# A change to a kernel

A Trainium2 kernel in raw Bass. Each change is traced through the code before it is run; then its result is given, and at the end why.

## The inputs

From the reference program:

~~~python
kernel_name = 'mk_flamingo_gated_d2_seqx_r4_afc3c6'
~~~

The reference program's inputs, by name, type and shape:

~~~text
x: float32 [32, 100, 256]
ctx_768: float32 [32, 361, 192]
mask_BxS2_bk0: bool [32, 361]
g_xattn: float32 [2]
g_ffn: float32 [2]
L0_xattn_Wq: float32 [256, 512]
L0_xattn_Wk: float32 [192, 512]
L0_xattn_Wv: float32 [192, 512]
L0_xattn_Wo: float32 [512, 256]
L0_xattn_bo: float32 [256]
L0_ffn_moe_router: float32 [256, 8]
L0_ffn_moe_w13: float32 [8, 256, 1024]
L0_ffn_moe_w2: float32 [8, 512, 256]
L1_xattn_ln_x_g: float32 [192]
L1_xattn_ln_x_b: float32 [192]
L1_xattn_ln_l_g: float32 [256]
L1_xattn_ln_l_b: float32 [256]
L1_xattn_qn_g: float32 [64]
L1_xattn_kn_g: float32 [64]
L1_xattn_Wq: float32 [256, 256]
L1_xattn_Wkv: float32 [512, 192]
L1_xattn_Wlkv: float32 [512, 256]
L1_xattn_Wo: float32 [256, 256]
L1_xattn_bo: float32 [256]
L1_ffn_Wg: float32 [16, 256]
L1_ffn_W1: float32 [16, 256, 256]
L1_ffn_b1: float32 [16, 256]
L1_ffn_W2: float32 [16, 256, 256]
L1_ffn_b2: float32 [16, 256]
L1_ffn_W3: float32 [16, 256, 256]
L1_ffn_b3: float32 [16, 256]
~~~

## The kernel

This version passes the check below. Parts that the changes do not touch are left out, as marked.

~~~python
import math
from contextlib import ExitStack
import numpy as np
import concourse.bass as bass
from concourse import mybir
F32 = mybir.dt.float32
F32R = mybir.dt.float32r
I32 = mybir.dt.int32
U32 = mybir.dt.uint32
U8 = mybir.dt.uint8
ALU = mybir.AluOpType
ACT = mybir.ActivationFunctionType
AX = mybir.AxisListType.X
B, N, D = 32, 100, 256
S, C = 361, 192
TOKENS = B * N
P = 128
# ... lines 18 to 32 left out
E1, TOP1, F1 = 16, 4, 256
# ... lines 34 to 40 left out
NT0, NT1 = most_tiles(E0, TOP0), most_tiles(E1, TOP1)
class Count:
    def __init__(self, sem):
        self.sem, self.n = sem, 0
# ... lines 45 to 48 left out
def build(nc, a, out):
    top = ExitStack()
    dram = {}
    dram["table0"] = nc.dram_tensor("table0", (E0 * REGION + (NT0 + 3) * P, 2), I32, kind="Internal").ap()
# ... lines 53 to 57 left out
        def sb(name, shape, dt=F32):
            return stack.enter_context(nc.sbuf_tensor(name, list(shape), dt))
        def ps(name, shape):
            return stack.enter_context(nc.psum_tensor(name, list(shape), F32))
        def sem(name):
            return stack.enter_context(nc.semaphore(name))
        return sb, ps, sem
    with top:
        sb, ps, sem = maker(top)
        c = dict(
# ... lines 68 to 70 left out
            token=sb("token", [N, 1], I32), base=sb("base", [P, E1]),
            region=sb("region", [P, E1]), upto_at=-(-nc.sbuf_base // 32) * 32, upto=sb("upto", [P, E1, E1]), tile=sb("tile", [P, 1]), landed=sb("landed", [P, 1]),
            expert_at=-(-nc.sbuf_base // 32) * 32, expert_w=sb("expert_w", [P, 3 * E0 * 2 * F0]),
            dead_at=-(-nc.sbuf_base // 32) * 32, wq1=sb("wq1", [P, 2, I1]), wkv1=sb("wkv1", [CK, 2, 2 * I1]), wlkv1=sb("wlkv1", [P, 2, 2 * I1]),
            wo1=sb("wo1", [P, 2, D]), wr1=sb("wr1", [P, 2, E1]), bo1=sb("bo1", [N, D]),
            dead_end=nc.sbuf_base, cx_g=sb("cx_g", [CK, 2]), cx_b=sb("cx_b", [CK, 2]), lt_g=sb("lt_g", [P, 2]), lt_b=sb("lt_b", [P, 2]),
# ... lines 77 to 83 stand in the diff
        c["wk0"] = c["expert_w"][:, 0:2 * I0].rearrange("p (k n) -> p k n", k=2)
        c["wv0"] = c["expert_w"][:, 2 * I0:4 * I0].rearrange("p (k n) -> p k n", k=2)
        c["empty"] = c["expert_w"][:, 4 * I0:4 * I0 + 2 * SPARE].bitcast(I32).rearrange("p (r c) -> p r c", c=2)
        at_empty = 4 * I0 + 2 * SPARE + D
        c["empty_rows"] = c["expert_w"][:, at_empty:at_empty + 2 * ROW].rearrange("p (t c) -> p t c", t=2)
        c["zero"] = c["expert_w"][:, 4 * I0 + 2 * SPARE:4 * I0 + 2 * SPARE + D]
        first = ExitStack()
        with first:
            sb, ps, sem = maker(first)
            c.update(high_at=nc.sbuf_base, w13_high=sem("w13_high"), w13_low=sem("w13_low"))
            slab = sb("slab", [P, E0 * 4 * F0])
            c["w13_hi"] = nc.alloc_sbuf_tensor_at("w13_hi", [P, E0, 2, 2 * F0], F32R, offset=c["high_at"])
            only_attention = ExitStack()
            with only_attention:
                sb, ps, sem = maker(only_attention)
                c.update(wq0=sb("wq0", [P, 2, I0]), wo0=sb("wo0", [P, 4, D]),
                         wr0=sb("wr0", [P, 2, E0]), bo0=sb("bo0", [N, D]))
                setup(nc, maker, a, dram, c)
                attention0(nc, maker, a, dram, c)
            experts(nc, maker, a, dram, c, 0)
# ... lines 104 to 110 stand in the diff
    w = c["expert_w"]
    E, F = (E0, F0) if layer == 0 else (E1, F1)
    KF = F // P
    w13 = w[:, 0:E * 4 * F].rearrange("p (e k f) -> p e k f", e=E, k=2)
    w2 = w[:, E * 4 * F:E * 4 * F + E * KF * D].rearrange("p (e k d) -> p e k d", e=E, k=KF)
    return w13, w2
W0_LOADS, W1_LOADS = 2 * E0, 3 * E1
LATE_W2 = 6
PLANNED = 18
def load_experts0(s, a, c):
    w13, w2 = expert_views(c, 0)
    loaded = c["experts0_loaded"]
    for e in range(E0):
        s.dma_start(w13[:, e], a["L0_ffn_moe_w13"][e].rearrange("(k p) f -> p k f", p=P)).then_inc(loaded, 16)
        if e < E0 - LATE_W2:
            s.dma_start(w2[:, e], a["L0_ffn_moe_w2"][e].rearrange("(k p) d -> p k d", p=P)).then_inc(loaded, 16)
def load_late_w2(s, a, c):
    w13, w2 = expert_views(c, 0)
# ... lines 129 to 132 left out
def load_experts1(s, a, c):
    w13, w2 = expert_views(c, 1)
    loaded = c["experts1_loaded"]
    for e in range(E1):
        s.dma_start(w13[:, e, :, 0:F1], a["L1_ffn_W1T"][e].rearrange("(k p) f -> p k f", p=P)).then_inc(loaded, 16)
        s.dma_start(w13[:, e, :, F1:2 * F1], a["L1_ffn_W3T"][e].rearrange("(k p) f -> p k f", p=P)).then_inc(loaded, 16)
# ... lines 139 to 143 left out
def fill(s, dram, c):
    filled = c["filled"]
    t = dram["table0"]
    assert t.shape[0] % SPARE == 0
    blocks = t.shape[0] // SPARE
    full = t.rearrange("(b r) c -> b (r c)", r=SPARE)
    for block in range(0, blocks, P):
        m = min(P, blocks - block)
        s.dma_start(full[block:block + m], c["empty"][0:m].rearrange("p r c -> p (r c)")).then_inc(filled, 16)
    for row in range(TOKENS, TOKENS + SPARE, P):
        for n in ("xn0", "acc0", "acc1"):
            s.dma_start(dram[n][row:row + P], c["zero"]).then_inc(filled, 16)
    trailing = dram["rows1"][E1 * REGION:].rearrange("(t two p) c -> p t two c", two=2, p=P)
    for two in range(2):
        s.dma_start(trailing[:, :, two, :], c["empty_rows"][:, two, :].unsqueeze(1).to_broadcast([P, TRAILING // 2, ROW])).then_inc(filled, 16)
def fills(dram):
    return -(-(dram["table0"].shape[0] // SPARE) // P) + 6 + 2
def load_attention1(nc, s, a, c):
    loaded = c["w1_loaded"]
# ... lines 163 to 174 left out
def setup(nc, maker, a, dram, c):
    stack = ExitStack()
    with stack:
        sb, ps, sem = maker(stack)
# ... lines 179 to 181 left out
        with nc.Block() as block:
            @block.gpsimd
            def _(g):
# ... lines 185 to 208 left out
            def _(s):
                for n, src in (("wk0", "L0_xattn_Wk"), ("wv0", "L0_xattn_Wv")):
                    s.dma_start(c[n][:, 0, :], a[src][0:P]).then_inc(c["kv0_loaded"], 16)
                    s.dma_start(c[n][0:CR, 1, :], a[src][P:C]).then_inc(c["kv0_loaded"], 16)
                    s.dma_start(c[n][P - CR:P, 1, :], a[src][P:C]).then_inc(c["kv0_loaded"], 16)
            @block.vector
            def _(v):
# ... lines 216 to 221 left out
            def _(s):
                loaded = c["w0_loaded"]
# ... lines 224 to 239 left out
def router_tiles(sb, L):
    return dict(
        x1=sb("x1" + L, [N, 2, D]), xm=sb("xm" + L, [N, 2, D]),
        st1=sb("st1" + L, [N, 6]), mv1=sb("mv1" + L, [N, 2]), rstd1=sb("rstd1" + L, [N, 2]),
        xmT=sb("xmT" + L, [P, 2, N]), sc=sb("sc" + L, [N, 3, E1]),
        top_v=sb("top_v" + L, [N, 8]), top_i=sb("top_i" + L, [N, 8], U32), top_f=sb("top_f" + L, [N, TOP1]),
        hot=sb("hot" + L, [N, TOP1, E1]), hit=sb("hit" + L, [N, TOP1, E1]), chosen=sb("chosen" + L, [N, E1]),
        slot_of=sb("slot_of" + L, [N, E1]), pos_f=sb("pos_f" + L, [N, TOP1]), tmp=sb("tmp" + L, [N, 8]),
        pos=sb("pos" + L, [N, 2, TOP1], U32), slot=sb("slot" + L, [N, 2, TOP1, 2], I32),
    )
def bias_views(c):
    b2 = c["late"][:, 0:E1 * F1].rearrange("p (e f) -> p e f", e=E1)
    b13 = c["late"][:, E1 * F1:3 * E1 * F1].rearrange("p (e k f) -> p e k f", e=E1, k=2)
    return b2, b13
BIAS_LOADS = 5
def make_high(s, c, which):
    w13, w2 = expert_views(c, 0)
    w_hi = c["w13_hi"]
    for e in which:
        s.activation(w_hi[:, e], w13[:, e], ACT.Copy).then_inc(c["w13_high"], 1)
def make_low(v, c, which):
    w13, w2 = expert_views(c, 0)
    w_hi = c["w13_hi"]
    for e in which:
        v.wait_ge(c["w13_high"], e + 1)
        v.tensor_tensor(w13[:, e].bitcast(F32R), w13[:, e], w_hi[:, e].bitcast(F32), ALU.subtract).then_inc(c["w13_low"], 1)
def attention0(nc, maker, a, dram, c):
# ... lines 267 to 274 left out
    with stack:
        sb, ps, sem = maker(stack)
# ... lines 277 to 285 left out
        for name, shape, dt in (("wk_hi", (P, 2, I0), F32R), ("wk_lo", (P, 2, I0), F32R), ("wv_hi", (P, 2, I0), F32R),
# ... lines 287 to 289 left out
            views.append(nc.alloc_sbuf_tensor_at(name, list(shape), dt, offset=taken))
            taken += -(-4 * math.prod(shape[1:]) // 32) * 32
        assert taken <= c["high_at"] + 4 * 4 * E0 * F0
        wk_hi, wk_lo, wv_hi, wv_lo, cT, c_hi, c_lo, k_hi, vv, q_hi, prob = views
        k_lo = nc.alloc_sbuf_tensor_at("k_lo", [P, 2, pairs, SE], F32R, offset=c["late_w2_at"])
        q_lo = nc.alloc_sbuf_tensor_at("q_lo", [P, 2, pairs, N], F32R, offset=c["late_w2_at"] + 4 * 2 * pairs * SE)
        after = c["late_w2_at"] + 4 * 2 * pairs * (SE + N)
        wo_hi = nc.alloc_sbuf_tensor_at("wo_hi", [P, 4, D], F32R, offset=after)
        wo_lo = nc.alloc_sbuf_tensor_at("wo_lo", [P, 4, D], F32R, offset=after + 16 * D)
        o_lo = nc.alloc_sbuf_tensor_at("o_lo", [P, pairs, N], F32R, offset=after + 32 * D)
        assert 2 * pairs * (SE + N) + 8 * D + pairs * N <= LATE_W2 * 4 * D
        r = router_tiles(sb, "0")
        slot_w = r["slot"][:, :, :, 1].bitcast(F32)
        f, fi = sb("tilef0", [P, 3, E0]), sb("tilei0", [P, 2, E0], I32)
        ahead, past = sb("tileu0", [P, E0, E0]), sb("tilege0", [P, 2, E0])
# ... lines 305 to 311 stand in the diff
        xt_mm, k_mm, q_mm, v_mm = sem("xt_mm0"), sem("k_mm0"), sem("q_mm0"), sem("v_mm0")
        xt_out, k_out, q_out, v_out = sem("xt_out0"), sem("k_out0"), sem("q_out0"), sem("v_out0")
        c_high, c_low = sem("c_high"), sem("c_low")
        k_low, q_low, o_low = sem("k_low0"), sem("q_low0"), sem("o_low0")
        wo_split = sem("wo_split")
# ... lines 317 to 320 left out
        x1_done, ln1_dve, ln1_pool = sem("x1_done0"), sem("ln1_dve0"), sem("ln1_pool0")
# ... lines 322 to 326 left out
        with nc.Block() as block:
            @block.sync
            def _(s):
# ... lines 330 to 344 left out
                def store(b):
                    if b >= 1:
                        s.wait_ge(stored, 32 * b)
                    s.wait_ge(x1_done, b + 1)
                    s.dma_start(acc_b[b], r["x1"][:, b % 2, :]).then_inc(stored, 16)
                    s.wait_ge(ln1_dve, nth(LN, b, "done"))
                    s.dma_start(xn_b[b], r["xm"][:, b % 2, :]).then_inc(stored, 16)
# ... lines 352 to 357 left out
                for b in range(B):
# ... lines 359 to 364 left out
                    if b == 2:
                        load_attention1(nc, s, a, c)
                    if b == B - 4:
                        s.wait_ge(c["filled"], 16 * fills(dram))
                        load_experts0(s, a, c)
# ... lines 370 to 376 stand in the diff
                    before = uses.index((b, use)) - 2
                    if before < 0:
                        return
                    b0, last = uses[before]
                    if last == "xt":
# ... lines 382 to 406 left out
                def queries(b):
                    pq = bank(b, "q")
                    if b == 0:
                        t.wait_ge(c["w0_loaded"], 16 * W0_LOADED)
# ... lines 411 to 417 left out
                def vals(b, ch):
                    ph = bank(b, f"v{ch}")
                    t.wait_ge(c_low, b + 1)
                    if b == 0:
                        t.wait_ge(w_low, 2)
# ... lines 423 to 489 left out
                t.wait_ge(w_low, 1)
# ... lines 491 to 516 left out
                t.wait_ge(plan, PLANNED - 1)
                t.matmul(psY[0:1, 2 * P:3 * P], tf[:, 5:6], ident[:, :], start=True, stop=True)
                t.matmul(psY[0:1, 0:P], tf[:, 2:3], ident[:, :], start=True, stop=True)
                t.matmul(psY[0:1, P:2 * P], tf[:, 3:4], ident[:, :], start=True, stop=True).then_inc(plan, 1)
            @block.scalar
            def _(s):
                def x_transposed(b):
                    s.wait_ge(xt_mm, b + 1)
                    s.activation(xT[:, :, :], bank(b, "xt")[:, 0:2 * N].rearrange("p (k n) -> p k n", k=2), ACT.Copy).then_inc(xt_out, 1)
                def keys(b, m):
                    s.wait_ge(k_mm, 4 * b + m + 1)
                    s.activation(k_hi[:, b % 2, m, :], bank(b, f"k{m}")[:, 0:SE], ACT.Copy).then_inc(k_out, 1)
                def high(b):
# ... lines 530 to 532 left out
                    s.activation(c_hi[:, b % 2], cT[:, b % 2], ACT.Copy).then_inc(c_high, 1)
# ... lines 534 to 541 left out
                def values(b, p):
# ... lines 543 to 545 left out
                    s.activation(o_hi[:, p, :], psO[:, 0:N], ACT.Copy).then_inc(o_out, 1)
                def vals(b, ch):
                    s.wait_ge(v_mm, 3 * b + ch + 1)
                    s.activation(vv[:, b % 2, ch, :], bank(b, f"v{ch}")[0:CH, :], ACT.Copy).then_inc(v_out, 1)
                def y_transposed(b):
                    s.wait_ge(yt_mm, b + 1)
                    s.activation(r["xmT"][:, :, :], psY[:, 0:2 * N].rearrange("p (k n) -> p k n", k=2), ACT.Copy).then_inc(yt_out, 1)
# ... lines 553 to 557 left out
                s.wait_ge(c["w0_loaded"], 16 * W0_LOADED)
# ... lines 559 to 592 left out
            def _(v):
# ... lines 594 to 599 left out
                def norm(b):
                    v.wait_ge(ln_pool, nth(RS, b, "rstd"))
                    v.tensor_scalar(xn[:, b % 2, :], x[:, b % 2, :], mv[:, 0:1], rstd[:, 1:2], ALU.subtract, ALU.mult).then_inc(ln_dve, 1)
                def low(b):
                    v.wait_ge(c_high, b + 1)
                    v.tensor_tensor(c_lo[:, b % 2], cT[:, b % 2, 0], c_hi[:, b % 2, 0].bitcast(F32), ALU.subtract)
                    v.tensor_tensor(c_hi[CR:P, b % 2, 1], cT[CR:P, b % 2, 1], c_hi[CR:P, b % 2, 1].bitcast(F32),
                                    ALU.subtract).then_inc(c_low, 1)
# ... lines 608 to 611 left out
                def queries_low(b):
                    v.wait_ge(q_out, b + 1)
                    v.scalar_tensor_tensor(q_lo[:, b % 2, :, :], bank(b, "q")[:, 0:pairs * N].rearrange("p (m n) -> p m n", m=pairs),
                                           DH ** -0.5, q_hi[:, b % 2, :, :].bitcast(F32), ALU.mult, ALU.subtract).then_inc(q_low, 1)
                def keys_low(b, m):
                    v.wait_ge(k_out, 4 * b + m + 1)
                    v.tensor_tensor(k_lo[:, b % 2, m, :], bank(b, f"k{m}")[:, 0:SE], k_hi[:, b % 2, m, :].bitcast(F32),
                                    ALU.subtract).then_inc(k_low, 1)
                def values_low(b, p):
                    v.wait_ge(o_out, pairs * b + p + 1)
                    v.tensor_tensor(o_lo[:, p, :], psO[:, 0:N], o_hi[:, p, :].bitcast(F32), ALU.subtract).then_inc(o_low, 1)
# ... lines 623 to 635 left out
                def y_add(b):
                    v.wait_ge(wo_mm, b + 1)
                    v.wait_ge(xb_done, b + 1)
                    if b >= 2:
                        v.wait_ge(stored, 32 * (b - 1))
                    x1, par = r["x1"], b % 2
                    v.scalar_tensor_tensor(x1[:, par, :], psY[0:N, 0:D], tg_x, xb[:, par, :], ALU.mult, ALU.add).then_inc(x1_done, 1)
                    v.wait_ge(x1_done, b + 1)
# ... lines 644 to 646 left out
                def y_norm(b):
                    v.wait_ge(ln1_pool, nth(RS, b, "rstd"))
                    v.tensor_scalar(r["xm"][:, b % 2, :], r["x1"][:, b % 2, :], r["mv1"][:, 0:1], r["rstd1"][:, 1:2],
                                    ALU.subtract, ALU.mult).then_inc(ln1_dve, 1)
                def y_route(b):
# ... lines 652 to 667 left out
                    rt.inc(v.tensor_tensor(tmp[:, 0:1], top_v[:, 1:2], top_v[:, 0:1], ALU.subtract))
                def y_weights(b):
# ... lines 670 to 675 left out
                    if b >= 2:
                        v.wait_ge(slots_out, 32 * (b - 1))
# ... lines 678 to 680 left out
                def y_dispatch(b):
                    base, par = c["base"][:, 0:E0], b % 2
                    v.wait_ge(rk_mm, b + 1)
                    if b >= 2:
                        v.wait_ge(slots_out, 32 * (b - 1))
# ... lines 686 to 702 left out
                for n, (w, hi, lo) in enumerate(((c["wk0"], wk_hi, wk_lo), (c["wv0"], wv_hi, wv_lo))):
                    v.wait_ge(c["kv0_loaded"], 16 * 2 * KV0_LOADS)
                    v.tensor_copy(hi[:, :, :], w[:, :, :]).then_inc(w_high, 1)
                    v.wait_ge(w_high, n + 1)
                    v.tensor_tensor(lo[:, :, :], w[:, :, :], hi[:, :, :].bitcast(F32), ALU.subtract).then_inc(w_low, 1)
# ... lines 708 to 716 left out
                for i in range(-1, B + 2):
# ... lines 718 to 725 left out
                    if i == 8:
                        v.wait_ge(c["w1_loaded"], 16 * W1_LOADED)
# ... lines 728 to 731 left out
                    if i == -1:
                        v.tensor_copy(wo_hi[:, :, :], wo[:, :, :]).then_inc(wo_split, 1)
                        v.wait_ge(wo_split, 1)
                        v.tensor_tensor(wo_lo[:, :, :], wo[:, :, :], wo_hi[:, :, :].bitcast(F32), ALU.subtract).then_inc(wo_split, 1)
# ... lines 736 to 761 left out
                steps = Count(plan)
                def then(ins):
                    n = steps.inc(ins)
                    v.wait_ge(plan, n)
                then(v.tensor_tensor(f[:, 0, :], c["base"][:, 0:E0], c["region"][:, 0:E0], ALU.subtract))
# ... lines 767 to 775 left out
                then(v.tensor_tensor(tf[:, 2:3], c["tile"][:, :], tf[:, 1:2], ALU.subtract))
# ... lines 777 to 782 left out
                v.wait_ge(plan, PLANNED)
# ... lines 784 to 788 left out
            def _(g):
# ... lines 790 to 794 left out
                def add_bias(b):
                    g.wait_ge(x_in, 16 * (b + 1))
                    if b >= 2:
                        g.wait_ge(x1_done, b - 1)
# ... lines 799 to 809 left out
                def scatter(b, k):
                    if k == 0:
                        g.wait_ge(dispatch, nth(DISPATCH, b, "posi"))
                        g.wait_ge(route, nth(ROUTE0, b, "w3"))
                        if b == 0:
                            g.wait_ge(c["filled"], 16 * fills(dram))
                        if b >= 1:
                            g.wait_ge(slots_out, 32 * b)
                    g.indirect_dma_start(table, bass.IndirectOffsetOnAxis(r["pos"][:, b % 2, k:k + 1], 0),
                                         r["slot"][:, b % 2, k, :], None).then_inc(slots_out, 16)
# ... lines 820 to 824 left out
                for i in range(-1, B + 2):
                    at(i, normalise, 1)
                    at(i - 1, y_norm)
                    at(i, normalise, 2)
                    if i >= 0:
                        at(i + 1, add_bias)
                        at(i + 2, norm)
                    at(i - 2, scatter, 0)
# ... lines 833 to 839 stand in the diff
    tg_x, tg_f = c["tg"][0:N, 1:2], c["tg"][0:N, 3:4]
    wo, wr, bo = c["wo1"], c["wr1"], c["bo1"]
    acc, rows = dram["acc1"], dram["rows1"]
    acc_b = acc[0:TOKENS].rearrange("(b n) d -> b n d", n=N)
    x_b = dram["acc0"][0:TOKENS].rearrange("(b n) d -> b n d", n=N)
    ident, neghalf = c["ident"], c["neghalf"]
    stack = ExitStack()
    with stack:
        sb, ps, sem = maker(stack)
# ... lines 849 to 856 left out
        for parts, dims in ((CH, (2, NCH, C)), (CH, (NCH + 2, I1)), (CH, (3, NCH + 2, 2 * I1)), (N, (4, K1))):
            size = math.prod(dims)
            names = "abc"[0:len(dims)]
            views.append(c["late"][0:parts, taken:taken + size].rearrange(
# ... lines 861 to 866 left out
        pT = sb("pT1", [CH, 2, 2, nch, N])
        oT = sb("oT1", [P, pairs, N])
        xl = sb("xl", [N, 2, D])
        cst, cmv, crs = sb("cst", [CH, NCH, 6]), sb("cmv", [CH, NCH, 2]), sb("crs", [CH, 2, NCH])
        cTn = sb("cTn", [CK, 2, SP])
# ... lines 872 to 877 stand in the diff
        row = sb("row", [N, 4, ROW])
        pos = sb("pos_of", [N, 4, TOP1], U32)
        base_i = sb("base_i", [1, E1], I32)
        f, fi = sb("tilef", [P, 3, E1]), sb("tilei", [P, 2, E1], I32)
# ... lines 882 to 889 stand in the diff
        mask_done, xb_done = sem("mask_done"), sem("xb_done1")
        lt_mm, ct_mm, kv_mm, qt_mm, kt_mm = sem("lt_mm"), sem("ct_mm"), sem("kv_mm"), sem("qt_mm"), sem("kt_mm")
        lt_out, ct_out, kv_out, qt_out, kt_out = sem("lt_out"), sem("ct_out"), sem("kv_out"), sem("qt_out"), sem("kt_out")
        sqA, sqB, ssA, ssB = sem("sqA"), sem("sqB"), sem("ssA"), sem("ssB")
        rkA, rkB, knA, knB = sem("rkA"), sem("rkB"), sem("knA"), sem("knB")
# ... lines 895 to 899 left out
        x1_done, ln1_dve, ln1_pool = sem("x1_done1"), sem("ln1_dve1"), sem("ln1_pool1")
# ... lines 901 to 908 left out
        def load_bias(engine, lo, hi):
            engine.dma_start(b13[:, lo:hi, 0, :], a["L1_ffn_b1"][lo:hi].partition_broadcast(P)).then_inc(c["bias_in"], 16)
            engine.dma_start(b13[:, lo:hi, 1, :], a["L1_ffn_b3"][lo:hi].partition_broadcast(P)).then_inc(c["bias_in"], 16)
        def empty_tails(engine, which):
            for e in which:
                end = engine.value_load(base_i[0:1, e:e + 1], min_val=e * REGION, max_val=e * REGION + TOKENS)
                engine.dma_start(rows[bass.ds(end, P), :], rows[E1 * REGION:E1 * REGION + P, :]).then_inc(emptied, 16)
        with nc.Block() as block:
            @block.sync
            def _(s):
# ... lines 919 to 933 left out
                    s.dma_start(ctx[0:S - 2 * CH, b % 2, 2, :], rows[2 * CH:S]).then_inc(c_in, 16)
                    s.dma_start(m8[:, b % 2, :], a["mask"][b].partition_broadcast(N)).then_inc(c_in, 16)
                def store(b):
                    if b >= 1:
                        s.wait_ge(stored, 16 * b)
# ... lines 939 to 944 stand in the diff
                    at(i + 4, load_x)
                    if i == B - 1:
                        s.wait_ge(ct_mm, 2 * B)
                        s.wait_ge(ssB, B)
                        s.wait_ge(o_mm, pairs * (B - 2))
                        s.dma_start(b2, a["L1_ffn_b2"].partition_broadcast(P)).then_inc(c["bias_in"], 16)
# ... lines 951 to 953 left out
                    at(i - 1, store)
                    if i == B - 1:
                        s.wait_ge(o_mm, pairs * (B - 1))
                        load_bias(s, 0, 6)
                    if i == B - 4:
# ... lines 959 to 965 stand in the diff
                    before = uses.index((b, use)) - 2
                    if before < 0:
                        return
                    b0, last = uses[before]
                    if last == "lt":
# ... lines 971 to 1096 left out
                t.wait_ge(plan, PLANNED)
                t.matmul(psY[0:1, 2 * P:3 * P], tf[:, 5:6], ident[:, :], start=True, stop=True)
                t.matmul(psY[0:1, 0:P], tf[:, 2:3], ident[:, :], start=True, stop=True)
                t.matmul(psY[0:1, P:2 * P], tf[:, 3:4], ident[:, :], start=True, stop=True).then_inc(plan, 1)
            @block.scalar
            def _(s):
# ... lines 1103 to 1113 left out
                def qkv(b, j):
# ... lines 1115 to 1118 left out
                    s.activation(kv[0:rows, (b + 1) % 3, j, 0:cols], bank(b, QKV[j])[0:rows, 0:cols], ACT.Copy).then_inc(kv_out, 1)
# ... lines 1120 to 1124 left out
                def q_transposed(b):
                    s.wait_ge(qt_mm, b + 1)
                    src = bank(b, "qt")[:, 0:2 * N].rearrange("p (k n) -> p k n", k=2)
                    s.activation(qT[:, b % 2, :, :], src, ACT.Copy, scale=c["qk_s"][:, 0:1]).then_inc(qt_out, 1)
                def k_transposed(b, k):
                    s.wait_ge(kt_mm, 2 * b + k + 1)
                    s.activation(kT[:, b % 2, k, :], bank(b, f"kt{k}")[:, 0:K1], ACT.Copy).then_inc(kt_out, 1)
# ... lines 1132 to 1137 left out
                def normalise(b, p):
                    s.wait_ge(rcp_done, pairs * b + p + 1)
                    for h in range(2):
                        hh = 2 * p + h
                        s.activation(prob[:, hh, :], prob[:, hh, :], ACT.Copy, scale=rc[:, hh:hh + 1]).then_inc(prob_done, 1)
                def p_transposed(b, p):
                    s.wait_ge(t_mm, pairs * b + p + 1)
                    s.activation(pT[:, p % 2, :, :, :], psT[0:CH, :, 0:nch * N].rearrange("p h (j n) -> p h j n", j=nch), ACT.Copy).then_inc(t_out, 1)
                def values(b, p):
                    s.wait_ge(o_mm, pairs * b + p + 1)
                    s.activation(oT[:, p, :], psO[:, 0:N], ACT.Copy).then_inc(o_out, 1)
                def y_transposed(b):
                    s.wait_ge(yt_mm, b + 1)
                    s.activation(r["xmT"][:, :, :], psY[:, 0:2 * N].rearrange("p (k n) -> p k n", k=2), ACT.Copy).then_inc(yt_out, 1)
# ... lines 1152 to 1157 left out
                for i in range(-3, B + 1):
# ... lines 1159 to 1173 left out
                    at(i, normalise, 1)
                    at(i + 2, square, 0, 3, "kv1", ssA, sqA)
                    at(i, p_transposed, 0)
                    at(i + 2, qkv, 4)
                    at(i + 2, qkv, 3)
# ... lines 1179 to 1184 stand in the diff
            def _(v):
                rt, dp = Count(route), Count(dispatch)
                def ctx_stats(b):
                    v.wait_ge(c_in, 48 * (b + 1))
                    for j in range(NCH):
# ... lines 1190 to 1195 left out
                def ctx_norm(b):
                    v.wait_ge(ctx_pool, nth(RS, b, "rstd"))
                    for j in range(NCH):
                        ins = v.tensor_scalar(ctx[:, b % 2, j, :], ctx[:, b % 2, j, :], cmv[:, j, 0:1], crs[:, 1, j:j + 1],
                                              ALU.subtract, ALU.mult)
# ... lines 1201 to 1206 left out
                def x_norm(b):
# ... lines 1208 to 1210 left out
                    v.tensor_scalar(xl[:, b % 2, :], x[:, b % 4, :], mv[:, 0:1], rstd[:, 1:2], ALU.subtract, ALU.mult).then_inc(ln_dve, 1)
# ... lines 1212 to 1233 left out
                def y_add(b):
                    v.wait_ge(wo_mm, b + 1)
                    v.wait_ge(xb_done, b + 1)
                    if b >= 2:
                        v.wait_ge(stored, 16 * (b - 1))
                    x1, par = r["x1"], b % 2
                    v.scalar_tensor_tensor(x1[:, par, :], psY[0:N, 0:D], tg_x, xb[:, par, :], ALU.mult, ALU.add).then_inc(x1_done, 1)
                    v.wait_ge(x1_done, b + 1)
# ... lines 1242 to 1244 left out
                def y_norm(b):
                    v.wait_ge(ln1_pool, nth(RS, b, "rstd"))
                    if b >= 4:
                        v.wait_ge(slots_out[b % 2], 64 * (b // 2 - 1))
                    v.tensor_scalar(row[:, b % 4, 0:D], r["x1"][:, b % 2, :], r["mv1"][:, 0:1], r["rstd1"][:, 1:2],
                                    ALU.subtract, ALU.mult).then_inc(ln1_dve, 1)
# ... lines 1251 to 1342 left out
                steps = Count(plan)
                def then(ins):
                    n = steps.inc(ins)
                    v.wait_ge(plan, n)
                tile = c["tile"]
                then(v.tensor_copy(base_i[:, :], c["base"][0:1, 0:E1]))
                then(v.tensor_tensor(f[:, 0, :], c["base"][:, 0:E1], c["region"][:, 0:E1], ALU.subtract))
# ... lines 1350 to 1358 left out
                then(v.tensor_tensor(tf[:, 2:3], tile[:, :], tf[:, 1:2], ALU.subtract))
# ... lines 1360 to 1362 left out
                then(v.tensor_tensor(first[:, :], tile[:, :].to_broadcast([P, E1]), f[:, 2, :], ALU.is_equal))
                then(v.tensor_reduce(tf[:, 4:5], first[:, :], AX, ALU.max))
                then(v.scalar_tensor_tensor(tf[:, 5:6], tf[:, 4:5], 16.0, c["landed"][:, :], ALU.mult, ALU.add))
                assert steps.n == PLANNED
                v.wait_ge(plan, PLANNED + 1)
# ... lines 1368 to 1373 stand in the diff
                    g.wait_ge(mean_done, nth(LN, b, "aggr"))
                    g.tensor_scalar(part, in_, scale, eps, ALU.mult, ALU.add).then_inc(done, 1)
                    g.wait_ge(done, nth(RS, b, "ve"))
                    g.tensor_tensor(out_, part, power, ALU.pow).then_inc(done, 1)
                def y_norm(b):
# ... lines 1379 to 1397 left out
                def add_bias(b):
                    g.wait_ge(x_in, 16 * (b + 1))
                    if b >= 2:
                        g.wait_ge(x1_done, b - 1)
                    g.tensor_tensor(xb[:, b % 2, :], x[:, b % 4, :], bo[:, :], ALU.add).then_inc(xb_done, 1)
                def scatter(b, k):
                    if k == 0:
                        g.wait_ge(dispatch, nth(DISPATCH, b, "posi"))
                        g.wait_ge(route, nth(ROUTE1, b, "w3"))
                        if b >= 2:
                            g.wait_ge(slots_out[b % 2], 64 * (b // 2))
                    g.indirect_dma_start(rows, bass.IndirectOffsetOnAxis(pos[:, b % 4, k:k + 1], 0),
                                         row[:, b % 4, :], None).then_inc(slots_out[b % 2], 16)
                g.memset(kv[96:CH, :, 0:2, :], 0.0).then_inc(padded, 1)
                g.wait_ge(padded, 1)
                for i in range(-3, B + 4):
# ... lines 1414 to 1416 left out
                    at(i - 3, scatter, 0)
                    at(i + 1, rms, 0, 3, ssA, rkA)
                    at(i + 1, rms, 3, 5, ssB, rkB)
                    at(i + 1, mask)
                    at(i - 3, scatter, 1)
# ... lines 1422 to 1429 stand in the diff
    E, topk, F = (E0, TOP0, F0) if L0 else (E1, TOP1, F1)
    NT = NT0 if L0 else NT1
    table, acc, xn_rows = dram[f"table{layer}"], dram[f"acc{layer}"], dram[f"xn{layer}"]
    ident, tile_e, tile_r, tile_s = c["ident"], c["tile_e"], c["tile_r"], c["tile_s"]
    w13, w2 = expert_views(c, layer)
    w_loaded = c["experts0_loaded"] if L0 else c["experts1_loaded"]
    w_total = 16 * (W0_LOADS if L0 else W1_LOADS)
    KF = F // P
    LOOK, RING = 3, 8
    assert NT + LOOK <= P
    stack = ExitStack()
    with stack:
        sb, ps, sem = maker(stack)
        psX, psG, psU = ps("psX" + L, [P, 512]), ps("psG" + L, [P, 2, 512]), ps("psU" + L, [P, 2, 512])
        psH, psD = ps("psH" + L, [P, 512]), ps("psD" + L, [P, 2, 512])
        slots = sb("slots" + L, [P, RING, 2], I32)
        slot_w = slots[:, :, 1].bitcast(F32)
        xg = sb("xg" + L, [P, 4, D])
        if L0:
            w_hi = c["w13_hi"]
            x_hi, x_lo = sb("xg_hi", [P, 2, 2, P], F32R), sb("xg_lo", [P, 2, 2, P], F32R)
        else:
            xT = sb("xgT" + L, [P, 2, 2, P])
        gate, hid = sb("gate" + L, [P, 2, F]), sb("hid" + L, [P, 2, F])
        hT = sb("hT" + L, [P, 2, KF, P])
        y = sb("y" + L, [P, 4, D])
        if not L0:
# ... lines 1457 to 1463 stand in the diff
            x_low = sem("x_low")
        hid_done, y_done = sem("hid_done" + L), sem("y_done" + L)
        if not L0:
            pre_done, yb_done = sem("pre_done1"), sem("yb_done1")
        with nc.Block() as block:
            @block.gpsimd
            def _(g):
# ... lines 1471 to 1476 left out
                def scatter(j):
                    if 1 <= j < 3:
                        g.wait_ge(scattered[(j - 1) % 2], 16 * ((j - 1) // 2 + 1))
                    elif j >= 3:
                        landed = g.value_load(tile_s[0:1, j:j + 1], min_val=16 * ((j - 1) // 2), max_val=16 * ((j - 1) // 2 + 1))
                        g.wait_ge(scattered[(j - 1) % 2], landed)
                        g.sem_inc(c["order_known"], 1)
                    if j >= 2:
                        g.wait_ge(scattered[j % 2], 16 * (j // 2))
# ... lines 1486 to 1491 stand in the diff
                for j in range(NT):
                    gather(j + LOOK)
                    if j >= 2:
# ... lines 1495 to 1502 stand in the diff
            def _(v):
                if L0:
                    make_low(v, c, range(3, E))
                else:
                    v.wait_ge(bias_in, 16 * 3)
                def low(j):
                    v.wait_ge(x_out, j + 1)
                    v.tensor_tensor(x_lo[:, j % 2, :, :], psX[:, 0:2 * P].rearrange("p (k n) -> p k n", k=2),
                                    x_hi[:, j % 2, :, :].bitcast(F32), ALU.subtract).then_inc(x_low, 1)
                def hidden(j):
# ... lines 1513 to 1519 left out
                    else:
                        e = v.value_load(tile_e[0:1, j:j + 1], min_val=0, max_val=E - 1)
# ... lines 1522 to 1527 left out
                        v.tensor_tensor(hid[:, r, :], pre[:, r, F:2 * F], gate[:, r, :], ALU.mult).then_inc(hid_done, 1)
                def weighted(j):
# ... lines 1530 to 1532 left out
                    else:
                        e = v.value_load(tile_e[0:1, j:j + 1], min_val=0, max_val=E - 1)
# ... lines 1535 to 1538 left out
                    if j >= 4:
                        v.wait_ge(scattered[j % 2], 16 * (j // 2 - 1))
# ... lines 1541 to 1553 left out
            @block.sync
            def _(s):
                def load(j):
                    if j >= RING:
                        s.wait_ge(scattered[j % 2], 16 * ((j - RING) // 2 + 1))
                    if j >= 4:
# ... lines 1560 to 1565 stand in the diff
                    load(j)
            @block.scalar
            def _(s):
                def x_transposed(j):
                    s.wait_ge(x_mm, j + 1)
                    if j >= 2:
                        s.wait_ge(u_mm if L0 else g_mm, j - 1)
                    s.activation(x_hi[:, j % 2, :, :] if L0 else xT[:, j % 2, :, :], psX[:, 0:2 * P].rearrange("p (k n) -> p k n", k=2), ACT.Copy).then_inc(x_out, 1)
                def silu(j):
# ... lines 1575 to 1580 left out
                    else:
                        s.wait_ge(pre_done, j + 1)
                        s.activation(gate[:, r, :], pre[:, r, 0:F], ACT.Silu).then_inc(g_out, 1)
                def h_transposed(j):
# ... lines 1585 to 1587 left out
                    s.activation(hT[:, j % 2, :, :], psH[:, 0:F].rearrange("p (k n) -> p k n", k=KF), ACT.Copy).then_inc(h_out, 1)
                if L0:
                    pass
                else:
                    s.dma_start(bias[:, :, 0, :], a["L1_ffn_b1"].partition_broadcast(P)).then_inc(bias_in, 16)
                    s.dma_start(bias[:, :, 1, :], a["L1_ffn_b3"].partition_broadcast(P)).then_inc(bias_in, 16)
                    s.dma_start(bias[:, :, 2, :], a["L1_ffn_b2"].partition_broadcast(P)).then_inc(bias_in, 16)
# ... lines 1595 to 1611 left out
            def _(t):
# ... lines 1613 to 1619 left out
                def split(ps, r, e, cols):
                    for k in range(2):
                        hi, lo = w_hi[:, bass.ds(e, 1), k, cols], w13[:, bass.ds(e, 1), k, cols].bitcast(F32R)
# ... lines 1623 to 1626 left out
                def up(j, e):
                    r = j % 2
                    if not L0:
# ... lines 1630 to 1632 left out
                        for k in range(2):
                            mm = t.matmul(psG[:, r, :], xT[:, r, k, :], w13[:, bass.ds(e, 1), k, 0:512], start=k == 0, stop=k == 1)
# ... lines 1635 to 1639 left out
                    split(psG[:, r, :], r, e, slice(0, F)).then_inc(g_mm, 1)
                    if j >= 2:
                        t.wait_ge(hid_done, j - 1)
                    split(psU[:, r, :], r, e, slice(F, 2 * F)).then_inc(u_mm, 1)
# ... lines 1644 to 1661 left out
                def expert(j):
                    return t.value_load(tile_e[0:1, j:j + 1], min_val=0, max_val=E - 1)
                t.wait_ge(c["w13_low"], E)
# ... lines 1665 to 1685 left out
def experts1(nc, maker, a, dram, c):
    E, F, NT = E1, F1, NT1
    acc, rows = dram["acc1"], dram["rows1"]
    ident, tile_e, tile_r, tile_s = c["ident"], c["tile_e"], c["tile_r"], c["tile_s"]
    w13, w2 = expert_views(c, 1)
    KF, RING = F // P, 12
    stack = ExitStack()
# ... lines 1693 to 1699 stand in the diff
        x_hi, xT = sb("x_hi1", [P, 2, P], F32R), sb("xT1", [P, 2, P])
        x_lo = nc.alloc_sbuf_tensor_at("x_lo1", [P, 2, P], F32R, offset=c["upto_at"])
        b2, b13 = bias_views(c)
        hid, hT = sb("hid1", [P, 2, F]), sb("hT1", [P, 2, KF, P])
        y = sb("y1", [P, 4, D])
        row_token, row_w = xr[:, :, D:D + 1].bitcast(U32), xr[:, :, D + 1:ROW]
        rows_in = [sem(f"rows_in{q}") for q in range(4)]
        scattered = [sem(f"scattered{q}_1") for q in range(2)]
# ... lines 1708 to 1714 stand in the diff
            def _(g):
                def scatter(j):
                    if 1 <= j < 3:
                        g.wait_ge(scattered[(j - 1) % 2], 16 * ((j - 1) // 2 + 1))
                    elif j >= 3:
                        landed = g.value_load(tile_s[0:1, j:j + 1], min_val=16 * ((j - 1) // 2), max_val=16 * ((j - 1) // 2 + 1))
                        g.wait_ge(scattered[(j - 1) % 2], landed)
                        g.sem_inc(c["order_known"], 1)
                    if j >= 2:
                        g.wait_ge(scattered[j % 2], 16 * (j // 2))
# ... lines 1725 to 1730 stand in the diff
                g.wait_ge(scattered[1], 16 * (NT // 2))
            @block.vector
            def _(v):
                def expert(j):
                    return v.value_load(tile_e[0:1, j:j + 1], min_val=0, max_val=E - 1)
                def low(j):
                    v.wait_ge(x_high, j + 1)
                    v.tensor_tensor(x_lo[:, j % 2, :], psX[:, 0, 0:P], x_hi[:, j % 2, :].bitcast(F32), ALU.subtract).then_inc(x_low, 1)
# ... lines 1739 to 1744 left out
                def hidden(j):
# ... lines 1746 to 1748 left out
                    v.tensor_tensor(hid[:, j % 2, :], pre[:, j % 2, F:2 * F], pre[:, j % 2, 0:F], ALU.mult).then_inc(hid_done, 1)
                def weighted(j, e):
                    v.wait_ge(d_mm, j + 1)
                    if j >= 4:
                        v.wait_ge(scattered[j % 2], 16 * (j // 2 - 1))
                    v.tensor_tensor(y[:, j % 4, :], psD[:, j % 2, 0:D], b2[:, bass.ds(e, 1), :].rearrange("p e f -> p (e f)"),
# ... lines 1755 to 1762 stand in the diff
                low(0)
                low(1)
                v.wait_ge(c["bias_in"], 16 * BIAS_LOADS)
                biased(0, e_of[0])
                hidden(0)
                for j in range(NT):
                    if j + 2 < NT:
# ... lines 1770 to 1775 left out
                        weighted(j - 2, e_of[j - 2])
                    if j + 1 < NT:
                        hidden(j + 1)
                weighted(NT - 2, e_of[NT - 2])
                weighted(NT - 1, e_of[NT - 1])
# ... lines 1781 to 1786 stand in the diff
                    if j >= 4:
                        s.wait_ge(rows_in[j % 4], 16 * (j // 4))
                    at_row = s.value_load(tile_r[0:1, j:j + 1], min_val=0, max_val=rows.shape[0] - P)
                    s.dma_start(xr[:, j % RING, :], rows[bass.ds(at_row, P), :]).then_inc(rows_in[j % 4], 16)
            @block.scalar
            def _(s):
                def x_transposed(j):
# ... lines 1794 to 1796 left out
                    s.activation(x_hi[:, j % 2, :], psX[:, 0, 0:P], ACT.Copy).then_inc(x_high, 1)
                    s.activation(xT[:, j % 2, :], psX[:, 1, 0:P], ACT.Copy).then_inc(x_out, 1)
                def silu(j):
                    s.wait_ge(pre_done, j + 1)
                    s.activation(pre[:, j % 2, 0:F], pre[:, j % 2, 0:F], ACT.Silu).then_inc(g_out, 1)
                def h_transposed(j):
                    s.wait_ge(h_mm, j + 1)
# ... lines 1804 to 1812 stand in the diff
                    if j + 2 < NT:
                        x_transposed(j + 2)
                    silu(j)
                    if j >= 1:
                        h_transposed(j - 1)
                h_transposed(NT - 1)
            @block.tensor
            def _(t):
# ... lines 1821 to 1828 left out
                def up(j, e):
# ... lines 1830 to 1833 left out
                    hi, lo = w_hi[:, bass.ds(e, 1), :], w13[:, bass.ds(e, 1), 0, :].bitcast(F32R)
                    t.matmul(psG[:, r, :], xT[:, r, :], w13[:, bass.ds(e, 1), 1, :], start=True, stop=False)
# ... lines 1836 to 1854 left out
                def expert(j):
                    return t.value_load(tile_e[0:1, j:j + 1], min_val=0, max_val=E - 1)
                t.wait_ge(c["experts1_loaded"], 16 * W1_LOADS)
                x_transpose(0)
                x_transpose(1)
                t.wait_ge(w_low, 4)
# ... lines 1861 to 1904 left out
~~~

## The check

Each version is built for the chip and then run in the instruction-level simulator with its race detector on. The run must end, and the outputs must be finite and agree with the reference within bounds. A version can fail by a data race, a semaphore race, a deadlock, NaN or inf, wrong values, a read of memory that it has not written, or a refusal by the build. The simulator fills memory that was never written with NaN and refuses most reads of bytes that still belong to an earlier tile.

## Change 1, to the kernel above

~~~diff
--- before.py
+++ after.py
@@ -77,7 +77,7 @@
             qk_g=sb("qk_g", [P, 2]), qk_s=sb("qk_s", [P, 1]),
             experts0_loaded=sem("experts0_loaded"), experts1_loaded=sem("experts1_loaded"),
             tile_e=sb("tile_e", [1, P], I32), tile_r=sb("tile_r", [1, P], I32), tile_s=sb("tile_s", [1, P], I32),
-            kv0_loaded=sem("kv0_loaded"), w0_loaded=sem("w0_loaded"), w1_loaded=sem("w1_loaded"), filled=sem("filled"), order_known=sem("order_known"),
+            kv0_loaded=sem("kv0_loaded"), w0_loaded=sem("w0_loaded"), w1_loaded=sem("w1_loaded"), stored0=sem("stored0"), slots0_out=sem("slots0_out"), scattered0=[sem(f"scattered{q}_0") for q in range(2)], filled=sem("filled"), order_known=sem("order_known"),
         )
         c["late_w2_at"] = c["expert_at"] + 4 * (E0 * 4 * F0 + (E0 - LATE_W2) * 4 * D)
         c["dead_bytes"] = c["dead_end"] - c["dead_at"]
@@ -104,7 +104,9 @@
         second = ExitStack()
         with second:
             sb, ps, sem = maker(second)
-            c.update(late=sb("late", [P, 3 * E1 * F1]), bias_in=sem("bias_in"), emptied=sem("emptied"))
+            c.update(late=sb("late", [P, 3 * E1 * F1]), bias_in=sem("bias_in"), stored1=sem("stored1"), rows_out=[sem(f"rows_out{k}") for k in range(2)], emptied=sem("emptied"))
+            c.update(w1_high=sem("w1_high"), w1_low=sem("w1_low"), w1_hi_at=-(-nc.sbuf_base // 32) * 32)
+            c["w1_hi"] = nc.alloc_sbuf_tensor_at("w13_hi1", [P, E1, 2 * F1], F32R, offset=c["w1_hi_at"])
             attention1(nc, maker, a, dram, c)
             experts1(nc, maker, a, dram, c)
 def expert_views(c, layer):
@@ -305,7 +307,7 @@
         tf, first = sb("tilet0", [P, 6]), sb("tilefirst0", [P, E0])
         plan = sem("plan0")
         x_in, c_in = sem("x_in0"), sem("c_in0")
-        stored, slots_out = sem("stored0"), sem("slots_out0")
+        stored, slots_out = c["stored0"], c["slots0_out"]
         ready, w_high, w_low = sem("ready0"), sem("w_high"), sem("w_low")
         gates_done, scale_done = sem("gates_done"), sem("scale_done")
         ln_dve, ln_pool, xb_done = sem("ln_dve0"), sem("ln_pool0"), sem("xb_done0")
@@ -370,7 +372,6 @@
                 s.wait_ge(wo_mm, B)
                 load_late_w2(s, a, c)
                 store(B - 1)
-                s.wait_ge(stored, 32 * B)
             @block.tensor
             def _(t):
                 def free(b, use):
@@ -833,7 +834,6 @@
                     at(i, normalise, 3)
                     at(i - 2, scatter, 1)
                     at(i + 1, normalise, 0)
-                g.wait_ge(slots_out, 32 * B)
 def attention1(nc, maker, a, dram, c):
     pairs = H1 // 2
     nch = NCH + 1
@@ -872,6 +872,8 @@
         ss, rk = sb("ss", [CH, NCH + 2, H1]), sb("rk", [CH, 3, NCH + 2, H1])
         m8 = sb("m8", [N, 2, S], U8)
         mb = sb("mb", [N, 2, K1])
+        assert nc.sbuf_base >= c["w1_hi_at"] + 4 * E1 * 2 * F1
+        w13_1 = expert_views(c, 1)[0]
         gmax, gtop, gidx = sb("gmax", [N, 8]), sb("gtop", [N, 8]), sb("gidx", [N, 8], U32)
         gidf, ghot, gok = sb("gidf", [N, TOPG]), sb("ghot", [N, TOPG, GROUPS]), sb("gok", [N, GROUPS])
         r = router_tiles(sb, "1")
@@ -882,8 +884,8 @@
         ahead, past = sb("tileu", [P, E1, E1]), sb("tilege", [P, 2, E1])
         tf, first = sb("tilet", [P, 6]), sb("tilefirst", [P, E1])
         x_in, c_in = sem("x_in1"), sem("c_in1")
-        stored, plan, emptied = sem("stored1"), sem("plan1"), c["emptied"]
-        slots_out = [sem(f"slots_out{k}_1") for k in range(2)]
+        stored, plan, emptied = c["stored1"], sem("plan1"), c["emptied"]
+        slots_out = c["rows_out"]
         ready, padded = sem("ready1"), sem("padded")
         ctx_dve, ln_dve = sem("ctx_dve"), sem("ln_dve1")
         ctx_pool, ln_pool = sem("ctx_pool"), sem("ln_pool1")
@@ -939,6 +941,9 @@
                     s.wait_ge(x1_done, b + 1)
                     s.dma_start(acc_b[b], r["x1"][:, b % 2, :]).then_inc(stored, 16)
                 for i in range(-4, B + 1):
+                    if i == -4:
+                        for q in range(2):
+                            s.wait_ge(c["scattered0"][q], 16 * len(range(q, NT0, 2)))
                     if i == -3:
                         s.wait_ge(ready, 1)
                     at(i + 3, load_c)
@@ -959,7 +964,6 @@
                         load_experts1(s, a, c)
                 s.wait_ge(plan, 1)
                 empty_tails(s, range(0, E1 // 2))
-                s.wait_ge(stored, 16 * B)
             @block.tensor
             def _(t):
                 def free(b, use):
@@ -1179,6 +1183,10 @@
                     at(i + 2, square, 3, 5, "kv2", ssB, sqB)
                     at(i + 3, lat_transposed)
                     at(i, p_transposed, 1)
+                s.wait_ge(x1_done, B)
+                s.wait_ge(c["experts1_loaded"], 16 * W1_LOADS)
+                for q in range(4):
+                    s.activation(c["w1_hi"][:, 4 * q:4 * q + 4, :], w13_1[:, 4 * q:4 * q + 4, 0, :], ACT.Copy).then_inc(c["w1_high"], 1)
                 s.wait_ge(plan, 1)
                 empty_tails(s, range(E1 // 2, E1))
             @block.vector
@@ -1368,6 +1376,10 @@
                 v.tensor_copy(c["tile_s"][:, :], psY[0:1, 2 * P:3 * P])
                 v.tensor_copy(c["tile_e"][:, :], psY[0:1, 0:P])
                 v.tensor_copy(c["tile_r"][:, :], psY[0:1, P:2 * P])
+                for q in range(2):
+                    v.wait_ge(c["w1_high"], q + 1)
+                    low_part = w13_1[:, 4 * q:4 * q + 4, 0, :]
+                    v.tensor_tensor(low_part.bitcast(F32R), low_part, c["w1_hi"][:, 4 * q:4 * q + 4, :].bitcast(F32), ALU.subtract).then_inc(c["w1_low"], 1)
             @block.gpsimd
             def _(g):
                 def root(b, out_, in_, part, mean_done, done, power, scale=1.0, eps=LN_EPS):
@@ -1422,8 +1434,6 @@
                     at(i + 3, x_norm)
                     at(i - 1, y_norm)
                     at(i + 3, ctx_norm)
-                g.wait_ge(slots_out[0], 64 * (B // 2))
-                g.wait_ge(slots_out[1], 64 * (B // 2))
 def experts(nc, maker, a, dram, c, layer):
     L0 = layer == 0
     L = str(layer)
@@ -1457,7 +1467,7 @@
             bias, pre, yb = sb("bias1", [P, E, 3, F]), sb("pre1", [P, 2, 2 * F]), sb("yb1", [P, 2, D])
         slots_in = [sem(f"slots_in{q}_{L}") for q in range(4)]
         gathered, bias_in = [sem(f"gathered{q}_{L}") for q in range(4)], None if L0 else sem("bias_in1")
-        scattered = [sem(f"scattered{q}_{L}") for q in range(2)]
+        scattered = c["scattered0"]
         x_mm, g_mm, u_mm, h_mm, d_mm = sem("x_mm" + L), sem("g_mm" + L), sem("u_mm" + L), sem("h_mm" + L), sem("d_mm" + L)
         x_out, g_out, h_out = sem("x_out" + L), sem("g_out" + L), sem("h_out" + L)
         if L0:
@@ -1486,6 +1496,7 @@
                     g.wait_ge(y_done, j + 1)
                     g.indirect_dma_start(acc, bass.IndirectOffsetOnAxis(slots[:, j % RING, 0:1].bitcast(U32), 0), y[:, j % 4, :], None,
                                          compute_op=ALU.add).then_inc(scattered[j % 2], 16)
+                g.wait_ge(c["stored0"], 32 * B)
                 gather(0)
                 gather(1)
                 gather(2)
@@ -1495,8 +1506,6 @@
                         scatter(j - 2)
                 scatter(NT - 2)
                 scatter(NT - 1)
-                g.wait_ge(scattered[0], 16 * ((NT + 1) // 2))
-                g.wait_ge(scattered[1], 16 * (NT // 2))
                 for q in range(4):
                     g.wait_ge(gathered[q], 16 * len(range(q, NT + LOOK, 4)))
             @block.vector
@@ -1560,6 +1569,7 @@
                         s.wait_ge(slots_in[j % 4], 16 * (j // 4))
                     row = s.value_load(tile_r[0:1, j:j + 1], min_val=0, max_val=table.shape[0] - P)
                     s.dma_start(slots[:, j % RING, :], table[bass.ds(row, P), :]).then_inc(slots_in[j % 4], 16)
+                s.wait_ge(c["slots0_out"], 32 * B)
                 for j in range(4):
                     load(j)
                 for j in range(4, NT + LOOK):
@@ -1693,7 +1703,8 @@
     with stack:
         sb, ps, sem = maker(stack)
         psX, psG, psH, psD = ps("psX1", [P, 2, 512]), ps("psG1", [P, 2, 512]), ps("psH1", [P, 512]), ps("psD1", [P, 2, 512])
-        w_hi = sb("w13_hi1", [P, E, 2 * F], F32R)
+        w_hi = c["w1_hi"]
+        sb("w13_hi_place", [P, (c["w1_hi_at"] + 4 * E * 2 * F - nc.sbuf_base) // 4])
         xr = nc.alloc_sbuf_tensor_at("xr", [P, RING, ROW], F32, offset=c["dead_at"])
         pre = sb("pre1", [P, 2, 2 * F])
         assert 4 * RING * ROW <= c["dead_bytes"]
@@ -1708,7 +1719,7 @@
         x_mm, g_mm, h_mm, d_mm = sem("x_mm1"), sem("g_mm1"), sem("h_mm1"), sem("d_mm1")
         x_out, g_out, h_out = sem("x_out1"), sem("g_out1"), sem("h_out1")
         x_high, x_low = sem("x_high1"), sem("x_low1")
-        w_high, w_low = sem("w_high1"), sem("w_low1")
+        w_low = c["w1_low"]
         pre_done, hid_done, yb_done, y_done = sem("pre_done1"), sem("hid_done1"), sem("yb_done1"), sem("y_done1")
         with nc.Block() as block:
             @block.gpsimd
@@ -1725,6 +1736,7 @@
                     g.wait_ge(y_done, j + 1)
                     g.indirect_dma_start(acc, bass.IndirectOffsetOnAxis(row_token[:, j % RING, :], 0), y[:, j % 4, :], None,
                                          compute_op=ALU.add).then_inc(scattered[j % 2], 16)
+                g.wait_ge(c["stored1"], 16 * B)
                 for j in range(NT):
                     scatter(j)
                 g.wait_ge(scattered[0], 16 * ((NT + 1) // 2))
@@ -1755,8 +1767,7 @@
                                     ALU.add).then_inc(yb_done, 1)
                     v.wait_ge(yb_done, j + 1)
                     v.tensor_scalar(y[:, j % 4, :], y[:, j % 4, :], row_w[:, j % RING, bass.ds(e, 1)], None, ALU.mult).then_inc(y_done, 1)
-                for q in range(4):
-                    v.wait_ge(w_high, q + 1)
+                for q in range(2, 4):
                     v.tensor_tensor(w13[:, 4 * q:4 * q + 4, 0, :].bitcast(F32R), w13[:, 4 * q:4 * q + 4, 0, :],
                                     w_hi[:, 4 * q:4 * q + 4, :].bitcast(F32), ALU.subtract).then_inc(w_low, 1)
                 e_of = [expert(j) for j in range(2)]
@@ -1781,6 +1792,8 @@
             @block.sync
             def _(s):
                 s.wait_ge(c["emptied"], 16 * E1)
+                for k in range(2):
+                    s.wait_ge(c["rows_out"][k], 64 * (B // 2))
                 for j in range(NT):
                     if j >= RING:
                         s.wait_ge(scattered[j % 2], 16 * ((j - RING) // 2 + 1))
@@ -1804,9 +1817,6 @@
                     if j >= 2:
                         s.wait_ge(d_mm, j - 1)
                     s.activation(hT[:, j % 2, :, :], psH[:, 0:F].rearrange("p (k n) -> p k n", k=KF), ACT.Copy).then_inc(h_out, 1)
-                s.wait_ge(c["experts1_loaded"], 16 * W1_LOADS)
-                for q in range(4):
-                    s.activation(w_hi[:, 4 * q:4 * q + 4, :], w13[:, 4 * q:4 * q + 4, 0, :], ACT.Copy).then_inc(w_high, 1)
                 x_transposed(0)
                 x_transposed(1)
                 for j in range(NT):
~~~

### Trace

1. The hunks in order.
 - Top level: new semaphores `stored0`, `slots0_out`, `scattered0[2]`.
 - `second`: `stored1`, `rows_out[2]`, `w1_high`, `w1_low`, and `w1_hi` placed at the byte after `late`.
 - attention0: `stored`, `slots_out` renamed; the end waits `stored 32*B` (sync) and `slots_out 32*B` (gpsimd) go.
 - attention1: an assert on `sbuf_base`; renamed semaphores; sync waits `scattered0` at `i == -4`; the end waits on `stored` and both `slots_out` go; scalar makes `w1_hi`, vector makes low parts 0 and 1.
 - experts0: end waits on `scattered` go; gpsimd waits `stored0`, sync waits `slots0_out`.
 - experts1: `w_hi` taken from `c`, a place-holder tile, gpsimd waits `stored1`, sync waits `rows_out`, vector does quarters 2 and 3, scalar's high part is gone.

2. Sizes. `experts` uses all of psG's 512 columns for `slice(0, F)` in layer 0, and `late_w2_at` counts `4 * D` per expert, so KF = 4, F0 = 512. expert_w must hold 16*1024 + 16*512 = 24576 floats for layer 1 and has 3072*E0, so E0 is at least 8; E0 = 8 fits exactly. With that value the slab is 65536 bytes and `late` 49152. Offsets below count from the start of `late`/`slab`: `w1_hi` is 49152..81920.

3. attention0 to experts0. Does anything overwrite r["x1"], r["xm"], r["slot"] or r["pos"] while the last DMAs read them? `slots` lies at the start of what was `wq0`, and its load comes after `slots0_out` reaches 1024. `xg` is filled by gathers after gpsimd's `g.wait_ge(c["stored0"], 32 * B)` and after slots_in. x_hi, x_lo, gate, hid, hT and y all descend from a gather. So every write over the old router tiles follows both waits. The counts agree: two stores per batch, 32 in all, 1024. xn0 and acc0 are also read and accumulated only behind that wait. Closed.

4. experts0 to attention1. The last scatters read `y` and `slots` and accumulate into acc0. acc0 is read by load_x on sync, after waits of 16*len(range(q, NT0, 2)), the same values as the removed ones. In SBUF, `slots` is at 65536 and `y` near 86080. The first free-running printed write is `g.memset(kv[96:CH, :, 0:2, :], 0.0)`; kv is a view of `late`, below 49152, so it misses both. The other printed writers descend from sync loads after the wait. Initial lines of the vector and scalar bodies are left out. Closed as far as printed.

5. `w1_hi` written at the end of attention1 lies over tiles allocated before the assert (pT, oT, xl, mb and so on). Scalar first waits `x1_done` B: y_add(B-1) follows wo_mm and xb_done, so attention for the last batch has consumed these tiles. It then waits all 48 expert loads. Vector's in-place subtraction of quarter q waits `w1_high` q+1. Operands are SBUF to SBUF, F32R output as before. Is there a cycle? Scalar needs x1_done, made in vector's loop; vector waits w1_high only after its plan. Tensor's plan increment does not need scalar's new lines. No cycle.

6. Quarters 2 and 3 in experts1 have no `w1_high` wait. Their writer is scalar in the preceding Block. The kernel already carries `tile_e`, written by vector with no increment, to other engines across the same Block end, so engine work is joined there. `w_low` totals 2 + 2 = 4, as tensor waits. That join concerns engines; it does not tell the landing of a store on sync's queue, and the removed waits on `stored` supplied that.

7. attention1 to experts1, DRAM side. rows1 is read by sync after `emptied` and `rows_out` at 64*16 = 1024 each; acc1 is accumulated after `stored1` reaches 16*32 = 512. Closed for DRAM.

8. The SBUF side of the same boundary: who protects the source r["x1"] of `s.dma_start(acc_b[b], r["x1"][:, b % 2, :])` for b = 31? store(31) waits only `stored` 496 before issuing. y_add(31) waits 480. No later wait in attention1 asks for 512; `empty_tails` waits plan only. In experts1 only gpsimd asks for it, ahead of scatter(0). Sync, tensor, scalar and vector start tiles 0 to 3 without gpsimd: weighted waits on `scattered` only for j >= 4. So writes to pre, x_hi, xT, hid, hT and y for those tiles are not ordered after the store's read. Sync's `emptied` wait covers later DMAs, but the Trainium skill's DMA page says completion is not FIFO per issuing engine, so it does not imply that the store has finished.

9. Do the bytes meet? experts1: the place-holder ends at 81920, then pre 4096, x_hi 1024, xT 1024, hid 2048, hT 2048, y 4096: 81920 to about 96256. attention1: x1 is the first router tile, after six small g-tiles past the assert, so it begins a little above the base there, which is at least 81920. Printed tiles before it: pT 6400, oT 800, xl 2048, cTn about 2900, mb about 3900, m8 736, small ones about 500. The declarations of x, xb, qT and kT are left out; from their uses they come to roughly 4096, 2048, 1600 and 7700. That gives about 32 to 34 KB, just enough for the assert, and puts x1 near 82 to 84 KB, inside pre or the tiles after it. To escape, the unseen tiles would need some 13 KB more. The exact total cannot be formed.

10. row and pos_of, the sources of the last scatters, are safe: every write in experts1 over them descends from an xr load, which is after `rows_out`. xr itself lies in the dead weights. Only x1 has its release on an engine that does not gate the new writers.

11. Forecast. The handovers of acc0, rows1 and the split weights close. The removed `s.wait_ge(stored, 16 * B)` also guarded x1's bytes, and its replacement guards only acc1. An unordered DMA read against writes by vector or scalar is the likely first failure. What remains uncertain is the exact placement, and whether the detector treats the earlier store as ordered by later completions on sync's queue.

Verdict before the run: it fails with a data race (chance of passing: 36 in 100).

### Result

The version passed the check. It also gave the right result on a Trainium2 chip.

## Why change 1 passed

A near version deadlocked:

~~~text
DeadlockException: Deadlock detected!
simulate(): machine quiescent with 5 timeline(s) still parked — deadlock:
  Core 0: PE is stuck at I-42697 (TensorLoad, kernel.py:1863): w1_low (Sem185) is 2 and must be >= 4. Everything found on this core that adds to it has run; DVE I-31826 (TensorTensor, kernel.py:1382) is the last in program order.
  Core 0: ACT is stuck at I-41660 (EventSemaphore, just before kernel.py:1807): x_mm1 (Sem242) is 2 and must be >= 3. PE I-42742 (Matmult, kernel.py:1834) would add 1, but comes 15 instructions after I-42697, where PE is stuck; 112 more instructions would add to it.
[cut]
~~~

From that version to this one:

~~~diff
--- before.py
+++ after.py
@@ -1768,4 +1768,7 @@
                     v.wait_ge(yb_done, j + 1)
                     v.tensor_scalar(y[:, j % 4, :], y[:, j % 4, :], row_w[:, j % RING, bass.ds(e, 1)], None, ALU.mult).then_inc(y_done, 1)
+                for q in range(2, 4):
+                    v.tensor_tensor(w13[:, 4 * q:4 * q + 4, 0, :].bitcast(F32R), w13[:, 4 * q:4 * q + 4, 0, :],
+                                    w_hi[:, 4 * q:4 * q + 4, :].bitcast(F32), ALU.subtract).then_inc(w_low, 1)
                 e_of = [expert(j) for j in range(2)]
                 low(0)
~~~

One place to break was the low part of the weights, which is now made in two Blocks; the high part `w_hi` is made wholly in attention1. PE waits `t.wait_ge(w_low, 4)`, and `w_low` is now `c["w1_low"]`, fed from two places. attention1's `for q in range(2):` adds 2. experts1's `for q in range(2, 4):`, with `.then_inc(w_low, 1)`, adds the other 2.

The near version lacks that second loop. Its message fits: `w1_low (Sem185) is 2 and must be >= 4`, with DVE I-31826, the subtraction in attention1, the last thing that adds to it. PE stops at I-42697, so I-42742 never adds to `x_mm1`, and ACT parks at 2 of 3. The rule is semaphore arithmetic in the code: every count waited for must be issued by some instruction that can run.

The dropped DMA waits reappear before the DRAM uses: `stored0` at 1024, `slots0_out` at 1024, `scattered0` ahead of `load_x`, `rows_out` at 1024 each, `stored1` at 512. Why the last read of r["x1"] met no conflicting write is not settled by any run. Likely either the placements differ or the detector orders the pair.

The trace in hindsight. Step 8 went wrong as a forecast. Step 8 correctly saw that `stored1` 512 is waited for only by gpsimd, before scatter(0). Its conclusion that the writers are not ordered after the store's read was unproved. Those writers all descend from xr loads, which follow sync's `emptied` wait, and half of the DMAs counted there are issued on sync's queue after store(31). The Trainium skill's DMA page denies order for a later DMA that uses fewer engines than the earlier one, but says that on one engine's queue a later completion means earlier descriptors have finished reading. Step 9 then put x1 "near 82 to 84 KB, inside pre or the tiles after it".

That rested on guessed sizes for x, xb, qT and kT, and on the assert being met "just enough". The assert is only a lower bound, so x1 may lie past the 96256 that the printed experts1 tiles reach. Step 9 said the total could not be formed, yet step 11 still called the race likely. The printed code shows only that overlap was unproved; it does not prove it absent.

The recount of 14336 bytes above 81920 holds. Step 6, the 2 + 2 = 4 count, named exactly what the near version loses, but step 11 gave it little weight.

To carry over. When a loop feeding one semaphore is divided between two Blocks, add up the increments left in each and compare with the wait. Do not forecast an SBUF race from an overlap whose addresses rest on guessed tile sizes.
